# A change to a kernel

A Trainium2 kernel in Tile. Each change is traced through the code before it is run; then its result is given, and at the end why.

## The inputs

From the reference program:

~~~python
kernel_name = 'mk_macaron_d1_jaxref_r8_867f2d'
_drawn_inputs = setup_inputs
def setup_inputs(seed: int=0):
    np.random.seed(seed)
    _w = jnp.asarray
    def _L0_attn_setup():
        import jax, jax.numpy as jnp
        import numpy as np
        B, L, D = (2, 256, 128)
        H, HD = (16, 64)
        LD = 32
        key = jax.random.key(seed)
        ks = jax.random.split(key, 6)
        s = lambda fan_in: 1.0 / np.sqrt(fan_in)
        x_bld = jax.random.normal(ks[0], (B, L, D), dtype=jnp.float32)
        Wq = jax.random.normal(ks[1], (D, H, HD), dtype=jnp.float32) * s(D)
        Wkv_down = jax.random.normal(ks[2], (D, LD), dtype=jnp.float32) * s(D)
        Wk_up = jax.random.normal(ks[3], (LD, H, HD), dtype=jnp.float32) * s(LD)
        Wv_up = jax.random.normal(ks[4], (LD, H, HD), dtype=jnp.float32) * s(LD)
        Wout = jax.random.normal(ks[5], (H, HD, D), dtype=jnp.float32) * s(H * HD)
        return {'x_bld': x_bld, 'Wq': Wq, 'Wkv_down': Wkv_down, 'Wk_up': Wk_up, 'Wv_up': Wv_up, 'Wout': Wout}
    _L0_attn_in = _L0_attn_setup()
    def _L0_ffn_setup():
        import jax, jax.numpy as jnp
        import numpy as np
        INT4_QMAX = 7.0
        def simulate_quantize_int4(w):
            scale = jnp.max(jnp.abs(w)) / INT4_QMAX
            q = jnp.clip(jnp.round(w / scale), -8.0, 7.0)
            return q * scale
        key = jax.random.key(seed)
        k_x, k_w, k_bias, k_a, k_b = jax.random.split(key, 5)
        d_in, features, rank = (128, 128, 16)
        x = jax.random.normal(k_x, (4, 1024, d_in), dtype=jnp.float32)
        kernel = jax.random.normal(k_w, (d_in, features), dtype=jnp.float32)
        bias = jax.random.normal(k_bias, (features,), dtype=jnp.float32)
        a = jax.random.normal(k_a, (d_in, rank), dtype=jnp.float32) * (1.0 / np.sqrt(d_in))
        b = jax.random.normal(k_b, (rank, features), dtype=jnp.float32) * 0.01
        return {'x': x, 'kernel': kernel, 'bias': bias, 'a': a, 'b': b}
    _L0_ffn_in = _L0_ffn_setup()
    _d = {'L0_attn_x_bld': _L0_attn_in['x_bld'], 'L0_attn_Wq': _L0_attn_in['Wq'], 'L0_attn_Wkv_down': _L0_attn_in['Wkv_down'], 'L0_attn_Wk_up': _L0_attn_in['Wk_up'], 'L0_attn_Wv_up': _L0_attn_in['Wv_up'], 'L0_attn_Wout': _L0_attn_in['Wout'], 'L0_ffn_kernel': _L0_ffn_in['kernel'], 'L0_ffn_bias': _L0_ffn_in['bias'], 'L0_ffn_a': _L0_ffn_in['a'], 'L0_ffn_b': _L0_ffn_in['b']}
    _x0 = _d['L0_attn_x_bld']
    _d['L0_attn_x_bld'] = jax.random.normal(jax.random.fold_in(jax.random.key(seed), 1), (16, 512, 128), dtype=_x0.dtype)
    del _x0
    return _d
def setup_inputs(seed=0):
    import zlib
    import numpy as np
    out = dict(_drawn_inputs(seed))
    spreads = {}
    factors = {'L0_ffn_a': 8.0, 'L0_ffn_b': 8.0}
    for name, (base, spread) in spreads.items():
        noise = np.random.default_rng([zlib.crc32(name.encode()), seed]).standard_normal(out[name].shape)
        drawn = base * np.exp(spread * noise) if base else spread * noise
        out[name] = jnp.asarray(drawn.astype(out[name].dtype))
    for name, factor in factors.items():
        out[name] = (out[name] * factor).astype(out[name].dtype)
    return out
~~~

## The kernel

This version passes the check below. Parts that the changes do not touch are left out, as marked.

~~~python
from contextlib import ExitStack
import concourse.bass as bass
import concourse.tile as tile
from concourse import bass_isa, mybir
from concourse.bass import ts
from concourse.masks import make_causal_mask, make_identity
from concourse._compat import with_exitstack
F32 = mybir.dt.float32
BF16 = mybir.dt.bfloat16
AF = mybir.ActivationFunctionType
ALU = mybir.AluOpType
AX = mybir.AxisListType
PSUM = bass.MemoryType.PSUM
P = 128
EPS = 1e-5
MASK = -1e30
ROUND = 12582912.0
@with_exitstack
def macaron_kernel(
    ctx: ExitStack,
# ... lines 21 to 24 left out
    wk_t: bass.AP,
    wv_t: bass.AP,
    wout: bass.AP,
    ffn_w: bass.AP,
    ffn_bias: bass.AP,
    ffn_a_t: bass.AP,
    ffn_b: bass.AP,
    out: bass.AP,
):
    nc = tc.nc
    B, L, D = x.shape
    LD = wkv.shape[1]
    R = ffn_b.shape[0]
    HD = 64
    H = wq_t.shape[0] // HD
    NT = L // P
    NW = H * HD // P
    HG = P // LD
    NG = H // HG
    assert D == P and NT * P == L and L <= 512 and HG == 4 and H % HG == 0
    scale = HD**-0.5
    assert scale == 0.125
    const = ctx.enter_context(tc.tile_pool(name="const", bufs=1))
# ... lines 48 to 54 stand in the diff
    ps_o = ctx.enter_context(tc.tile_pool(name="ps_o", bufs=1, space=PSUM))
    ps_m = ctx.enter_context(tc.tile_pool(name="ps_m", bufs=1, space=PSUM))
    ctx.enter_context(tc.manual_schedule())
    nc.scalar.preload_act_table_set("natural_log_exp_and_others")
    def load_x(b):
        x_sb = io.tile([P, NT, D], F32, tag="x", name=f"x_{b}")
        nc.sync.dma_start(x_sb, x[b].rearrange("(t p) d -> p t d", p=P))
        return x_sb
    xs = {0: load_x(0)}
    w_sb = const.tile([P, D], F32, tag="w_sb", name="w_sb")
    nc.scalar.dma_start(w_sb, ffn_w)
    a_sb = const.tile([R, D], F32, tag="a_sb", name="a_sb")
    nc.scalar.dma_start(a_sb, ffn_a_t)
    b_sb = const.tile([R, D], F32, tag="b_sb", name="b_sb")
    nc.scalar.dma_start(b_sb, ffn_b)
    bias_sb = const.tile([P, D], F32, tag="bias_sb", name="bias_sb")
    nc.scalar.dma_start(bias_sb, ffn_bias.partition_broadcast(P))
    wkv_sb = const.tile([P, LD], F32, tag="wkv_sb", name="wkv_sb")
    nc.scalar.dma_start(wkv_sb, wkv)
    def load_heads(src, n, name):
        t = const.tile([P, NW, n], F32, tag=name, name=name)
        nc.sync.dma_start(t, src.rearrange("(t p) n -> p t n", p=P))
        return t
    wq_sb = load_heads(wq_t, D, "wq_sb")
    wk_sb = load_heads(wk_t, LD, "wk_sb")
    xs[1] = load_x(1)
    wv_sb = load_heads(wv_t, LD, "wv_sb")
    wo_sb = load_heads(wout, D, "wo_sb")
    ident = const.tile([P, P], F32, tag="ident", name="ident")
    make_identity(nc, ident)
    ones_b = const.tile([P, P], BF16, tag="ones_b", name="ones_b")
    nc.vector.memset(ones_b, 1.0)
    ones_f = const.tile([P, P], F32, tag="ones_f", name="ones_f")
    nc.vector.memset(ones_f, 1.0)
    terms = []
    for k in range(2):
        t3 = const.tile([P, NT, P], BF16, tag=f"terms{k}", name=f"terms{k}")
        nc.vector.memset(t3, 0.0)
        terms.append(t3)
    ident_b = const.tile([P, P], BF16, tag="ident_b", name="ident_b")
    nc.vector.tensor_copy(ident_b, ident)
    eye_b = const.tile([P, LD], BF16, tag="eye_b", name="eye_b")
    for h in range(HG):
        rows = slice(h * LD, (h + 1) * LD)
        nc.vector.tensor_copy(eye_b[rows, :], ident[rows, ts(h, LD)])
    eye2_b = const.tile([P, 2, LD], BF16, tag="eye2_b", name="eye2_b")
    for k in range(2):
        nc.vector.tensor_copy(eye2_b[:, k, :], eye_b)
    mask_w = const.tile([P, NT, P], BF16, tag="mask_w", name="mask_w")
    nc.gpsimd.memset(mask_w, 0.0)
    def masks():
        for h in range(HG):
            rows = slice(h * LD, (h + 1) * LD)
            nc.gpsimd.affine_select(
                mask_w[rows, :, :], mask_w[rows, :, :], pattern=[[-LD, NT], [1, P]],
                compare_op=ALU.is_ge, fill=MASK, base=0, channel_multiplier=-1,
            )
    idle = ps_o.tile([P, 512], F32, tag="o", name="idle")
    def keep_clock(n):
        for _ in range(n):
            nc.tensor.matmul(idle[:, :P], lhsT=ident, rhs=ident, start=True, stop=True)
    def split(v, n, name):
        c = const.tile([P, n], F32, tag=f"{name}_c", name=f"{name}_c")
        hi = const.tile([P, n], F32, tag=f"{name}_hi", name=f"{name}_hi")
        lo = const.tile([P, n], F32, tag=f"{name}_lo", name=f"{name}_lo")
        nc.vector.tensor_scalar(c, v, 4097.0, None, ALU.mult)
        nc.vector.tensor_tensor(hi, c, v, ALU.subtract)
        nc.vector.tensor_tensor(hi, c, hi, ALU.subtract)
        nc.vector.tensor_tensor(lo, v, hi, ALU.subtract)
        return hi, lo
    def divisor(den, name):
        rden = const.tile([P, 1], F32, tag=f"{name}_r", name=f"{name}_r")
        nc.vector.reciprocal(rden, den)
        nden = const.tile([P, 1], F32, tag=f"{name}_n", name=f"{name}_n")
        nc.vector.tensor_scalar(nden, den, -1.0, None, ALU.mult)
        return (rden, *split(nden, 1, f"{name}_sd"))
    def divide(num, den, n, name):
        rden, d_hi, d_lo = den
        q = const.tile([P, n], F32, tag=f"{name}_q", name=f"{name}_q")
        nc.vector.tensor_scalar(q, num, rden, None, ALU.mult)
        q_hi, q_lo = split(q, n, f"{name}_sq")
        rest = const.tile([P, n], F32, tag=f"{name}_e", name=f"{name}_e")
        nc.vector.scalar_tensor_tensor(rest, q_hi, d_hi, num, ALU.mult, ALU.add)
        nc.vector.scalar_tensor_tensor(rest, q_hi, d_lo, rest, ALU.mult, ALU.add)
        nc.vector.scalar_tensor_tensor(rest, q_lo, d_hi, rest, ALU.mult, ALU.add)
        nc.vector.scalar_tensor_tensor(rest, q_lo, d_lo, rest, ALU.mult, ALU.add)
        nc.vector.scalar_tensor_tensor(q, rest, rden, q, ALU.mult, ALU.add)
# ... lines 142 to 145 left out
    w_eff = const.tile([P, D], F32, tag="w_eff", name="w_eff")
    def largest_weight():
        wmax = const.tile([P, 1], F32, tag="wmax", name="wmax")
        nc.vector.tensor_reduce(wmax, w_sb, AX.X, ALU.max, apply_absolute_value=True)
        tp = ps_m.tile([P, 512], F32, tag="m", name="wmax_t")
        nc.tensor.transpose(tp[:1, :P], wmax, ident)
        top = const.tile([1, 1], F32, tag="wtop", name="wtop")
        nc.vector.tensor_reduce(top, tp[:1, :P], AX.X, ALU.max)
        row = const.tile([1, P], F32, tag="wrow", name="wrow")
        nc.vector.tensor_scalar(row, ones_f[:1, :], top, None, ALU.mult)
        tp = ps_m.tile([P, 512], F32, tag="m", name="wrow_t")
        nc.tensor.transpose(tp[:, :1], row, ident[:1, :1])
        wmax_all = const.tile([P, 1], F32, tag="wmax_all", name="wmax_all")
        nc.vector.tensor_copy(wmax_all, tp[:, :1])
        return wmax_all
    def quantised(qscale, ab):
        quant = divide(w_sb, divisor(qscale, "qw"), D, "qw")
        nc.vector.tensor_scalar(quant, quant, ROUND, -ROUND, ALU.add, ALU.add)
        nc.vector.tensor_scalar(quant, quant, 7.0, -8.0, ALU.min, ALU.max)
        nc.vector.tensor_scalar(quant, quant, qscale, None, ALU.mult)
        nc.vector.tensor_tensor(w_eff, ab[:, :D], quant, ALU.add)
        nc.vector.tensor_scalar(w_eff, w_eff, 0.5, None, ALU.mult)
    wqk = const.tile([P, NW, 2, LD], F32, tag="wqk", name="wqk")
    wqk_flat = wqk.rearrange("p t r c -> p (t r c)")
    wqk_ps = ps_s.tile([P, 2, 512], F32, tag="sx", name="wqk_ps")
    def query_weights():
        for t in range(NW):
            for r in range(2):
                rows = slice(r * HD, (r + 1) * HD)
                nc.tensor.matmul(
                    wqk_ps[:, r, ts(t, LD)], lhsT=wq_sb[rows, t, :], rhs=wk_sb[rows, t, :],
                    start=True, stop=True,
                )
    def query_weights_out():
        for r in range(2):
            nc.vector.tensor_scalar(
                wqk[:, :, r, :],
                wqk_ps[:, r, : NW * LD].rearrange("p (t c) -> p t c", c=LD),
                scale, None, ALU.mult,
            )
    wvo = const.tile([P, NG, D], F32, tag="wvo", name="wvo")
    def value_weights():
        for r in range(2):
            rows = slice(r * HD, (r + 1) * HD)
            acc = ps_m.tile([P, 512], F32, tag="m", name=f"wvo_ps{r}")
            for g in range(NG):
                for j in range(r, HG, 2):
                    nc.tensor.matmul(
                        acc[ts(j, LD), ts(g, D)], lhsT=wv_sb[rows, (g * HG + j) // 2, :],
                        rhs=wo_sb[rows, (g * HG + j) // 2, :], start=True, stop=True,
                    )
            for j in range(r, HG, 2):
                nc.vector.tensor_copy(
                    wvo[ts(j, LD), :, :], acc[ts(j, LD), : NG * D].rearrange("p (g d) -> p g d", d=D)
                )
            yield
    wkv4 = const.tile([P, HG, LD], F32, tag="wkv4", name="wkv4")
    wkv4_flat = wkv4.rearrange("p j c -> p (j c)")
    def latent_weights():
        for j in range(HG):
            nc.vector.tensor_copy(wkv4[:, j, :], wkv_sb)
    bias_bc = bias_sb.unsqueeze(1).to_broadcast([P, NT, D])
    def ln_stats(src, name, st, blocks):
        if "stats" not in st:
            st["stats"] = small.tile([P, NT, nc.vector.BN_STATS_DIM], F32, tag="stats", name=f"st_{name}")
            st["mv"] = small.tile([P, NT, 2], F32, tag="mv", name=f"mv_{name}")
        for t in blocks:
            nc.vector.bn_stats(st["stats"][:, t, :], src[:, t, :])
        for t in blocks:
            nc.vector.bn_aggr(st["mv"][:, t, :], st["stats"][:, t, :])
        if blocks[-1] == NT - 1:
            st["v"] = small.tile([P, NT], F32, tag="v", name=f"v_{name}")
            nc.vector.tensor_scalar(st["v"], st["mv"][:, :, 1], EPS, 1.0, ALU.add, ALU.mult)
    def ln_rstd(name, st):
        y = st["y"] = small.tile([P, NT], F32, tag="y", name=f"y_{name}")
        nc.scalar.activation(y, st["v"], AF.Ln)
        nc.scalar.activation(y, y, AF.Exp, scale=-0.5)
    def ln_apply(src, name, st):
        v, y = st["v"], st["y"]
        e = small.tile([P, NT], F32, tag="e", name=f"e_{name}")
        nc.vector.tensor_tensor(e, y, y, ALU.mult)
        nc.vector.tensor_tensor(e, e, v, ALU.mult)
        nc.vector.tensor_scalar(e, e, -0.5, 1.5, ALU.mult, ALU.add)
        nc.vector.tensor_tensor(y, y, e, ALU.mult)
        xn = st["xn"] = act2.tile([P, NT, D], F32, tag="xn", name=f"xn_{name}")
        for t in range(NT):
            nc.vector.tensor_scalar(
                xn[:, t, :], src[:, t, :], st["mv"][:, t, 0:1], st["y"][:, t : t + 1],
                ALU.subtract, ALU.mult,
            )
    def ln_turn(name, st, tag):
        tp = ps_m.tile([P, 512], F32, tag="m", name=f"tp_{name}")
        for t in range(NT):
            nc.tensor.transpose(tp[:, ts(t, P)], st["xn"][:, t, :], ident)
        xnt = st["t"] = act2.tile([P, L], F32, tag=tag, name=f"{tag}_{name}")
        nc.scalar.copy(xnt, tp[:, :L])
    def with_bias(src, name, engine):
# ... lines 243 to 252 stand in the diff
    def front(b, st):
        x_sb = xs.pop(b)
        if b + 2 < B:
            xs[b + 2] = load_x(b + 2)
        na, nb = f"a{b}", f"b{b}"
        a, c = {}, {}
        ln_stats(x_sb, na, a, (0, 1))
# ... lines 260 to 273 stand in the diff
        yield
        ln_stats(x1, nb, c, (2, 3))
        yield
        ln_rstd(nb, c)
        yield
        ln_apply(x1, nb, c)
        yield
        ln_turn(nb, c, "xnt_b")
# ... lines 282 to 482 stand in the diff
        return st["ot"]
    def reciprocals(st, g):
        rec = small.tile([P, HG * L // P], F32, tag="rec", name=f"rec_{st['b']}_{g}")
        nc.vector.reciprocal(rec, st["sums", g])
        recs = dram.tile([HG, L], F32, tag="recs", name=f"recs_{st['b']}_{g}")
        nc.sync.dma_start(recs.rearrange("h n -> (h n)").rearrange("(p n) -> p n", p=P), rec)
        rb = st["rb", g] = act2.tile([P, L], F32, tag="rb", name=f"rb_{st['b']}_{g}", bufs=3)
# ... lines 490 to 502 stand in the diff
                    yp[:, t, :], lhsT=st["ot"][:, g, ts(t, P)], rhs=wvo[:, g, :],
                    start=(g == 0 and t == 0), stop=(g == NG - 1), skip_group_check=True,
                )
        for g in range(NG - 1):
            project(g)
            yield
        project(NG - 1)
        x2 = io.tile([P, NT, D], F32, tag="x2", name=f"x2_{b}")
        stats = small.tile([P, NT, nc.vector.BN_STATS_DIM], F32, tag="stats", name=f"st_c{b}")
        mv = small.tile([P, NT, 2], F32, tag="mv", name=f"mv_c{b}")
        nc.vector.tensor_tensor(x2, yp, st["x1"], ALU.add)
        for t in range(NT):
            nc.vector.bn_stats(stats[:, t, :], x2[:, t, :])
        for t in range(NT):
            nc.vector.bn_aggr(mv[:, t, :], stats[:, t, :])
        v, y, e = (small.tile([P, NT], F32, tag=k, name=f"{k}_c{b}") for k in "vye")
        nc.vector.tensor_scalar(v, mv[:, :, 1], EPS, 1.0, ALU.add, ALU.mult)
        nc.scalar.activation(y, v, AF.Ln)
        nc.scalar.activation(y, y, AF.Exp, scale=-0.5)
        nc.vector.tensor_tensor(e, y, y, ALU.mult)
        nc.vector.tensor_tensor(e, e, v, ALU.mult)
        nc.vector.tensor_scalar(e, e, -0.5, 1.5, ALU.mult, ALU.add)
        nc.vector.tensor_tensor(y, y, e, ALU.mult)
        xn = act2.tile([P, NT, D], F32, tag="xn", name=f"xn_c{b}")
        xnt = act2.tile([P, NT, P], F32, tag="xnt_c", name=f"xnt_c_c{b}")
        tps = ps_s.tile([P, 2, 512], F32, tag="sx", name=f"tp_c{b}")
        fp = ps_o.tile([P, NT, D], F32, tag="o", name=f"fp_c{b}")
        x3 = io.tile([P, NT, D], F32, tag="x3", name=f"x3_c{b}")
        for t in range(NT):
            nc.vector.tensor_scalar(xn[:, t, :], x2[:, t, :], mv[:, t, 0:1], y[:, t : t + 1], ALU.subtract, ALU.mult)
        nc.vector.tensor_tensor(x2, x2, bias_bc, ALU.add)
        for t in range(NT):
            nc.tensor.transpose(tps[:, t // 2, ts(t % 2, P)], xn[:, t, :], ident)
        for u in range(2):
            nc.scalar.copy(xnt[:, ts(u, 2), :], tps[:, u, : 2 * P].rearrange("p (t n) -> p t n", n=P))
        for t in range(NT):
            nc.tensor.matmul(fp[:, t, :], lhsT=xnt[:, t, :], rhs=w_eff, start=True, stop=True)
        for u in range(2):
            nc.vector.tensor_tensor(x3[:, ts(u, 2), :], fp[:, ts(u, 2), :], x2[:, ts(u, 2), :], ALU.add)
            queue = nc.scalar if u else nc.sync
# ... lines 543 to 552 stand in the diff
    next(first)
    next(first)
    next(first)
    wmax_all = largest_weight()
    qscale = divide(wmax_all, seven, 1, "qs")
    query_weights()
    nc.vector.tensor_scalar(bias_sb, bias_sb, 0.5, None, ALU.mult)
    next(first)
    next(first)
    ab = ps_m.tile([P, 512], F32, tag="m", name="ab")
    nc.tensor.matmul(ab[:, :D], lhsT=a_sb, rhs=b_sb, start=True, stop=True)
    quantised(qscale, ab)
    keep_clock(14)
    next(first)
    next(first)
    next(first)
    next(first)
    next(first)
    query_weights_out()
    latent_weights()
    keep_clock(16)
    next(first)
    next(first)
    next(first)
# ... lines 577 to 584 stand in the diff
            todo.setdefault(base + x, []).append(gen)
    plan(first, 0, FIRST_STEPS)
    for b in range(1, B):
# ... lines 588 to 623 stand in the diff
    L0_attn_x_bld, L0_attn_Wq, L0_attn_Wkv_down, L0_attn_Wk_up, L0_attn_Wv_up, L0_attn_Wout,
    L0_ffn_kernel, L0_ffn_bias, L0_ffn_a, L0_ffn_b,
):
    import numpy as np
    import concourse.bacc as bacc
    from concourse.bass_utils import run_bass_kernel_spmd
    def heads_first(w):
        w = np.asarray(w)
        return w.reshape(w.shape[0], -1).T
    wout = np.asarray(L0_attn_Wout)
    bias = np.asarray(L0_ffn_bias)
    ins = {
        "x": L0_attn_x_bld,
        "wq_t": heads_first(L0_attn_Wq),
        "wkv": L0_attn_Wkv_down,
        "wk_t": heads_first(L0_attn_Wk_up),
        "wv_t": heads_first(L0_attn_Wv_up),
        "wout": wout.reshape(-1, wout.shape[2]),
        "ffn_w": L0_ffn_kernel,
        "ffn_bias": bias.reshape(1, -1),
        "ffn_a_t": np.asarray(L0_ffn_a).T,
        "ffn_b": L0_ffn_b,
# ... lines 646 to 648 left out
    for name, a in ins.items():
        a = np.ascontiguousarray(a)
        arrays[f"in_{name}_dram"] = a
        args.append(
            nc.dram_tensor(f"in_{name}_dram", a.shape, mybir.dt.from_np(a.dtype), kind="ExternalInput").ap()
        )
    shape = arrays["in_x_dram"].shape
    args.append(nc.dram_tensor("out_0_dram", shape, F32, kind="ExternalOutput").ap())
# ... lines 657 to 660 left out
~~~

## The check

Each version is built for the chip and then run in the instruction-level simulator with its race detector on. The run must end, and the outputs must be finite and agree with the reference within bounds. A version can fail by a data race, a semaphore race, a deadlock, NaN or inf, wrong values, a read of memory that it has not written, or a refusal by the build. The simulator fills memory that was never written with NaN and refuses most reads of bytes that still belong to an earlier tile. Tile gives a tile its slot at its first write; tiles of one tag take their slots in the order in which the code first writes them, while other ready work may be reordered; a deadlock over slots is found when the kernel is built.

## Change 1, to the kernel above

~~~diff
--- before.py
+++ after.py
@@ -48,7 +48,7 @@
     small = ctx.enter_context(tc.tile_pool(name="small", bufs=6))
     io = ctx.enter_context(tc.tile_pool(name="io", bufs=3))
     act2 = ctx.enter_context(tc.tile_pool(name="act2", bufs=2))
-    probs = ctx.enter_context(tc.tile_pool(name="probs", bufs=5))
+    probs = ctx.enter_context(tc.tile_pool(name="probs", bufs=2))
     dram = ctx.enter_context(tc.tile_pool(name="dram", bufs=4, space=bass.MemoryType.DRAM))
     ps_s = ctx.enter_context(tc.tile_pool(name="ps_s", bufs=2, space=PSUM))
     ps_t = ctx.enter_context(tc.tile_pool(name="ps_t", bufs=1, space=PSUM))
@@ -243,10 +243,15 @@
         xb = act2.tile([P, NT, D], F32, tag="xb", name=f"xb_{name}")
         engine.tensor_tensor(xb, src, bias_bc, ALU.add)
         return xb
+    def product(dst, w, mv, start=True, stop=True):
+        for h in range(HG):
+            nc.tensor.matmul(
+                dst[ts(h, LD), :], lhsT=w[:, ts(h, LD)], rhs=mv, start=start, stop=stop, skip_group_check=True
+            )
     def ffn(xnt, xb, name, tag, bufs):
         fp = ps_m.tile([P, NT, D], F32, tag="m", name=f"fp_{name}")
         for t in range(NT):
-            nc.tensor.matmul(fp[:, t, :], lhsT=xnt[:, ts(t, P)], rhs=w_eff, start=True, stop=True)
+            product(fp[:, t, :], xnt[:, ts(t, P)], w_eff)
         dst = io.tile([P, NT, D], F32, tag=tag, name=f"{tag}_{name}", bufs=bufs)
         nc.vector.tensor_tensor(dst, fp, xb, ALU.add)
         return dst
@@ -260,14 +265,18 @@
         yield
         ln_stats(x_sb, na, a, (2, 3))
         yield
+        if b:
+            xb = with_bias(x_sb, na, nc.gpsimd)
+            yield
         ln_rstd(na, a)
         yield
         ln_apply(x_sb, na, a)
         yield
         ln_turn(na, a, "xnt")
         yield
-        xb = with_bias(x_sb, na, nc.gpsimd if b else nc.vector)
-        yield
+        if not b:
+            xb = with_bias(x_sb, na, nc.vector)
+            yield
         x1 = st["x1"] = ffn(a["t"], xb, na, "x1", 6)
         yield
         ln_stats(x1, nb, c, (0, 1))
@@ -282,201 +291,239 @@
         xnt = c["t"]
         yield
         mp = ps_m.tile([P, 512], F32, tag="m", name=f"kt_ps_{b}")
-        nc.tensor.matmul(mp[:, :L], lhsT=wkv4_flat, rhs=xnt, start=True, stop=True)
+        product(mp[:, :L], wkv4_flat, xnt)
         kt = st["kt"] = act2.tile([P, L], F32, tag="kt", name=f"kt_{b}", bufs=3)
         nc.vector.tensor_copy(kt, mp[:, :L])
         yield
         qt = st["qt"] = act2.tile([P, NG, L], F32, tag="qt", name=f"qt_{b}", bufs=3)
         def query(g, mp):
-            nc.tensor.matmul(mp, lhsT=wqk_flat[:, ts(g, P)], rhs=xnt, start=True, stop=True)
+            product(mp, wqk_flat[:, ts(g, P)], xnt)
             nc.scalar.copy(qt[:, g, :], mp)
         if b:
             query(0, ps_m.tile([P, L], F32, tag="m", name=f"qt_ps_{b}_0"))
         else:
             query(0, ps_t.tile([P, 2, 512], F32, tag="tx", name=f"qt_ps_{b}_0")[:, 0, :])
         yield
+        query(1, ps_m.tile([P, L], F32, tag="m", name=f"qt_ps_{b}_1"))
+        yield
         mp = ps_m.tile([P, NT, LD], F32, tag="m", name=f"lat_ps_{b}")
         for t in range(NT):
-            nc.tensor.matmul(mp[:, t, :], lhsT=xnt[:, ts(t, P)], rhs=wkv_sb, start=True, stop=True)
+            product(mp[:, t, :], xnt[:, ts(t, P)], wkv_sb)
         lat = st["lat"] = act2.tile([P, NT, LD], F32, tag="lat", name=f"lat_{b}", bufs=3)
         nc.vector.tensor_copy(lat, mp)
         yield
-        for g in range(1, NG):
+        for g in range(2, NG):
             query(g, ps_m.tile([P, L], F32, tag="m", name=f"qt_ps_{b}_{g}"))
             yield
-    FRONT_STEPS = (-14, -13, -12, -8.5, -7, -2, 2, 4, 5, 6, 9.5, 11, 12, 14, 16, 18, 20, 22)
-    FIRST_STEPS = (1, 2, 6, 14)
-    SECOND_STEPS = (0, 0, 1, 1.5, 3, 3, 4, 5, 6, 7, 7.5, 9, 10, 12, 16, 18, 20, 22)
-    TAIL_STEPS = (4, 6, 8, 10, 16, 17, 18, 21.5, 22, 23, 24)
-    LAST_STEPS = (-4, -2, 0, 2, 2, 3, 4, 4.5, 6, 7, 8)
+    FRONT_STEPS = (-4, -3, -3, -2, 0.5, 1, 4, 5, 6, 6, 7.5, 9, 13, 14, 16, 17, 20, 23)
+    FIRST_STEPS = (1, 2, 7, 9)
+    SECOND_STEPS = (0, 0, 0, 1, 2.5, 3, 4, 5, 6, 6, 7.5, 8, 13, 14, 16, 17, 20, 23)
+    TAIL_STEPS = (5, 6, 7, 9, 10, 11, 12, 13.5, 15, 17, 19)
+    LAST_STEPS = (2, 3, 4, 4, 5, 5, 6, 6.5, 8, 8, 9)
     def tail(b, st):
         x2 = io.tile([P, NT, D], F32, tag="x2", name=f"x2_{b}")
+        c, nm = {}, f"c{b}"
         for t in range(NT):
             yp = ps_m.tile([P, D], F32, tag="m", name=f"yp_{b}_{t}")
             for g in range(NG):
-                nc.tensor.matmul(
-                    yp, lhsT=st["ot"][:, g, ts(t, P)], rhs=wvo[:, g, :],
-                    start=(g == 0), stop=(g == NG - 1),
-                )
+                product(yp, st["ot"][:, g, ts(t, P)], wvo[:, g, :], g == 0, g == NG - 1)
             nc.vector.tensor_tensor(x2[:, t, :], yp, st["x1"][:, t, :], ALU.add)
             yield
-        c, nm = {}, f"c{b}"
-        ln_stats(x2, nm, c, (0, 1))
-        yield
+            if t == 2:
+                ln_stats(x2, nm, c, (0, 1))
+                yield
         ln_stats(x2, nm, c, (2, 3))
         yield
         ln_rstd(nm, c)
         yield
         ln_apply(x2, nm, c)
         yield
+        ln_turn(nm, c, "xnt_c")
+        yield
         xb = with_bias(x2, nm, nc.gpsimd if b < B - 2 else nc.vector)
-        yield
-        ln_turn(nm, c, "xnt_c")
         yield
         x3 = ffn(c["t"], xb, nm, "x3", 3)
         nc.sync.dma_start(out[b].rearrange("(t p) d -> p t d", p=P), x3)
         yield
-    S_CHUNKS = (((3, 0),), ((1, 0), (0, 256)), ((2, 0),))
-    T_CHUNKS = (((0, 0, 256, 0), (1, 128, 128, 256)), ((0, 256, 256, 0), (1, 256, 256, 256)),
-                ((2, 256, 256, 0), (3, 384, 128, 256)))
-    T_COLS = (384, 512, 384)
-    def s_parts(sc, st, g, c, pair):
+    STEP = [(k, u, p) for u, k in ((0, 0), (0, 1), (0, 2), (1, 0), (1, 1)) for p in (0, 1)]
+    T_BLOCKS = (((0, 0, 512, 0),), ((3, 384, 128, 0), (1, 128, 384, P)))
+    def s_parts(sc, st, g, kind, u, pair):
         small_, large = [], []
+        diag = (sc[:, :, 384:].unsqueeze(2), sc[:, :, 256:].rearrange("p k (d n) -> p k d n", d=2),
+                sc.rearrange("p k (u n) -> p k u n", u=2)[:, :, :, P:])[kind]
         for s in range(NT):
             for k in range(2):
-                h = 2 * pair + k
-                rows = ts(h, LD)
-                if len(S_CHUNKS[c]) == 2:
-                    dst = sc[:, k, 128:384].rearrange("p (u n) -> p u n", u=2)[:, :, ts(s, LD)]
-                    eye = eye2_b[rows, :, :]
-                else:
-                    d = S_CHUNKS[c][0][0] * P
-                    dst = sc[:, k, d + s * LD : d + (s + 1) * LD]
-                    eye = eye_b[rows, :]
-                small_.append((dst, mask_w[rows, s, :], eye, s == 0, False))
-        for i, col in S_CHUNKS[c]:
-            for k0 in range(0, (i + 1) * P, 256):
-                n = min(256, (i + 1) * P - k0)
-                for k in range(2):
-                    rows = ts(2 * pair + k, LD)
-                    large.append((sc[:, k, col + k0 : col + k0 + n], st["qt"][rows, g, ts(i, P)],
-                                  st["kt"][rows, k0 : k0 + n], False, True))
-        return small_, large
-    def t_parts(sc, st, g, c, pair):
-        small_, large = [], []
-        for n_, (j, q0, n, col) in enumerate(T_CHUNKS[c]):
-            for k in range(2):
-                h = 2 * pair + k
-                small_.append((sc[:, k, col : col + n], ones_b[h * LD : h * LD + 3, :],
-                               st["rows", g][h * LD : h * LD + 3, q0 : q0 + n], n_ == 0, n_ == 1))
+                rows = ts(2 * pair + k, LD)
+                small_.append((diag[:, k, :, ts(s, LD)], mask_w[rows, s, :],
+                               eye2_b[rows, : diag.shape[2], :], s == 0, False))
+        for i, v, col in (((3, u, 0),), ((2, u, 0), (0, u, 384)), ((1, 0, 0), (1, 1, 256)))[kind]:
+            n = (i + 1) * P
             for k in range(2):
                 rows = ts(2 * pair + k, LD)
-                large.append((sc[:, k, col : col + n], st["kt"][rows, ts(j, P)],
-                              st["qt"][rows, g, q0 : q0 + n], False, n_ == 0))
-        return small_[:2], large + small_[2:]
-    def burst(s_unit, t_unit, odd):
+                large.append((sc[:, k, col : col + n], st["qt"][rows, g + v, ts(i, P)], st["kt"][rows, :n],
+                              False, True))
+        return small_, large
+    def t_parts(sc, st, g, kind, u, pair):
+        small_, large = [], []
+        for k in range(2):
+            h = 2 * pair + k
+            rows = ts(h, LD)
+            bank = sc[:, k, :]
+            if kind < 2:
+                for n_, (j, q0, n, col) in enumerate(T_BLOCKS[kind]):
+                    small_.append((bank[:, col : col + n], ones_b[h * LD : h * LD + 3, :],
+                                   st["rows", g + u][h * LD : h * LD + 3, q0 : q0 + n], n_ == 0, False))
+                    large.append((bank[:, col : col + n], st["kt"][rows, ts(j, P)],
+                                  st["qt"][rows, g + u, q0 : q0 + n], False, True))
+            else:
+                both = bank.rearrange("p (b u n) -> p u b n", b=2, u=2)
+                for v in range(2):
+                    small_.append((both[:, v], ones_b[h * LD : h * LD + 3, :],
+                                   st["rows", g + v][h * LD : h * LD + 3, 256:].rearrange("p (b n) -> p b n", b=2),
+                                   v == 0, False))
+                large.append((both, st["kt"][rows, ts(2, P)],
+                              st["qt"][rows, g : g + 2, 256:].rearrange("p u (b n) -> p u b n", b=2), False, True))
+        half = len(small_) // 2
+        small_ = [x for two in zip(small_[:half], small_[half:]) for x in two]
+        half = len(large) // 2
+        return small_, [x for two in zip(large[:half], large[half:]) for x in two]
+    def probabilities(st, g, kind):
+        if ("pt", kind, g) not in st:
+            st["pt", kind, g] = probs.tile(
+                [P, 2, 4, 2, P], F32, tag=f"pt{kind}", name=f"pt{kind}_{st['b']}_{g}", bufs=1 if kind == 2 else 2
+            )
+        return st["pt", kind, g]
+    def burst(s_at, t_at, r):
+        kind, u, pair = STEP[r]
         lists = []
-        if t_unit:
-            st, g, c, pair = t_unit
-            pool, tag = (ps_s, "sx") if odd and not s_unit else (ps_t, "tx")
-            tx = pool.tile([P, 2, 512], F32, tag=tag, name=f"tx_{st['b']}_{g}_{c}_{pair}")
-            lists.append(t_parts(tx, *t_unit))
-        if s_unit:
-            st, g, c, pair = s_unit
-            sx = ps_s.tile([P, 2, 512], F32, tag="sx", name=f"sx_{st['b']}_{g}_{c}_{pair}")
-            lists.append(s_parts(sx, *s_unit))
-        for kind in range(2):
-            seqs = [x[kind] for x in lists]
+        if t_at:
+            st, g = t_at
+            pool, tag = (ps_s, "sx") if r % 2 and not s_at else (ps_t, "tx")
+            tx = pool.tile([P, 2, 512], F32, tag=tag, name=f"tx_{st['b']}_{g}_{r}")
+            lists.append(t_parts(tx, st, g, kind, u, pair))
+        if s_at:
+            st, g = s_at
+            sx = ps_s.tile([P, 2, 512], F32, tag="sx", name=f"sx_{st['b']}_{g}_{r}")
+            lists.append(s_parts(sx, st, g, kind, u, 1 - pair))
+        for size in range(2):
+            seqs = [x[size] for x in lists]
             for i in range(0, max(map(len, seqs), default=0), 2):
                 for seq in seqs:
                     for dst, w, mv, first, last in seq[i : i + 2]:
                         nc.tensor.matmul(dst, lhsT=w, rhs=mv, start=first, stop=last, skip_group_check=True)
-        if s_unit:
-            st, g, c, pair = s_unit
+        if s_at:
+            st, g = s_at
             if ("nmax", g) not in st:
-                st["nmax", g] = small.tile([P, NT, HG], F32, tag="nmax", name=f"nmax_{st['b']}_{g}")
-            for i, col in S_CHUNKS[c]:
+                st["nmax", g] = small.tile([P, 2, NT, HG], F32, tag="nmax", name=f"nmax_{st['b']}_{g}")
+            nmax = st["nmax", g]
+            heads = ts(1 - pair, 2)
+            if kind < 2:
+                for i, col in (((3, 0),), ((2, 0), (0, 384)))[kind]:
+                    nc.vector.tensor_reduce(
+                        nmax[:, u, i, heads], sx[:, :, col : col + (i + 1) * P], AX.X, ALU.max, negate=True
+                    )
+            else:
                 nc.vector.tensor_reduce(
-                    st["nmax", g][:, i, ts(pair, 2)], sx[:, :, col : col + (i + 1) * P], AX.X, ALU.max,
-                    negate=True,
+                    nmax[:, :, 1, heads], sx.rearrange("p k (u n) -> p u k n", u=2), AX.X, ALU.max, negate=True
                 )
-        if t_unit:
-            st, g, c, pair = t_unit
-            if pair == 0:
-                st["pt", g, c] = probs.tile([P, HG, 512], F32, tag="pt", name=f"pt_{st['b']}_{g}_{c}")
-            pt = st["pt", g, c][:, ts(pair, 2), :]
-            n = T_COLS[c]
-            nc.scalar.activation(pt[:, :, :n], tx[:, :, :n], AF.Exp)
-            if c != 1:
-                diag = pt.rearrange("p h (u n) -> p h u n", u=2)[:, :, :, :P]
-                nc.gpsimd.affine_select(
-                    diag, diag, pattern=[[0, 2], [0, 2], [1, P]], compare_op=ALU.is_ge, fill=0.0,
-                    base=0, channel_multiplier=-1,
-                )
-    def maxima(st, g, k):
-        t3 = terms[k].rearrange("p i (h c) -> p i h c", c=LD)
-        left = st["nmax", g]
-        for r in range(3):
-            nc.gpsimd.tensor_copy(t3[:, :, :, r], left)
-            if r < 2:
-                rest = small.tile([P, NT, HG], F32, tag=f"rest{r}", name=f"rest{r}_{st['b']}_{g}")
-                nc.gpsimd.tensor_tensor(rest, left, t3[:, :, :, r], ALU.subtract)
+        if t_at:
+            st, g = t_at
+            pt = probabilities(st, g + (u if kind < 2 else 0), kind)[:, pair]
+            nc.scalar.activation(
+                pt.rearrange("p b k n -> p k b n"), tx.rearrange("p k (b n) -> p k b n", n=P), AF.Exp
+            )
+            diag = pt[:, : (1 if kind == 0 else 2)].rearrange("p b k n -> p (b k) n")
+            nc.gpsimd.affine_select(
+                diag, diag, pattern=[[0, diag.shape[1]], [1, P]], compare_op=ALU.is_ge,
+                fill=0.0, base=0, channel_multiplier=-1,
+            )
+    def maxima(st, g, u):
+        t3 = terms[u].rearrange("p i (h c) -> p i h c", c=LD)
+        left = st["nmax", g][:, u]
+        for k in range(3):
+            nc.gpsimd.tensor_copy(t3[:, :, :, k], left)
+            if k < 2:
+                rest = small.tile([P, NT, HG], F32, tag=f"rest{k}", name=f"rest{k}_{st['b']}_{g + u}")
+                nc.gpsimd.tensor_tensor(rest, left, t3[:, :, :, k], ALU.subtract)
                 left = rest
-    def maxima_t(st, g, k):
-        tp = ps_m.tile([P, NT, P], F32, tag="m", name=f"mt_{st['b']}_{g}")
+    def maxima_t(st, g, u):
+        tp = ps_m.tile([P, NT, P], F32, tag="m", name=f"mt_{st['b']}_{g + u}")
         for i in range(NT):
-            for h in range(HG):
-                nc.tensor.matmul(tp[ts(h, LD), i, :], lhsT=terms[k][:, i, ts(h, LD)], rhs=ident_b, start=True, stop=True)
-        rows = st["rows", g] = act2.tile([P, NT * P], BF16, tag="rows", name=f"rows_{st['b']}_{g}", bufs=3)
-        nc.scalar.copy(rows, tp.rearrange("p i q -> p (i q)"))
-    def add_blocks(st, g, c, pair):
-        n = 256 if c == 1 else P
+            product(tp[:, i, :], terms[u][:, i, :], ident_b)
+        rows = st["rows", g + u] = act2.tile([P, L], BF16, tag="rows", name=f"rows_{st['b']}_{g + u}", bufs=4)
+        nc.vector.tensor_copy(rows, tp.rearrange("p i q -> p (i q)"))
+    def add_01(st, g, pair):
         if pair == 0:
-            st["both", g, c] = probs.tile([P, HG, n], F32, tag=f"both{n}", name=f"both_{st['b']}_{g}_{c}", bufs=2 if c == 1 else 3)
-        heads = ts(pair, 2)
-        pt = st["pt", g, c][:, heads, :]
-        q = 256 - n
-        nc.gpsimd.tensor_tensor(st["both", g, c][:, heads, :], pt[:, :, q : q + n], pt[:, :, 256 : 256 + n], ALU.add)
-    def values(st, g, c):
-        half = 0 if c == 0 else 1
-        if c < 2:
-            st["o_ps"] = ps_o.tile([P, 512], F32, tag="o", name=f"o_{st['b']}_{g}_{half}")
-        o_ps, pt = st["o_ps"], st["pt", g, c]
-        parts = [(0, st["lat"][:, j, :], pt[:, :, col : col + n], q0 - 256 * half) for j, q0, n, col in T_CHUNKS[c]]
-        if direct(st, g):
-            parts += [(256, ones_f[:, :LD], src, q) for _, _, src, q in parts]
-        else:
-            both = st["both", g, c]
-            if c != 1:
-                parts.append((256, ones_f[:, :LD], pt[:, :, :P], 0))
-            parts.append((256, ones_f[:, :LD], both, 256 - both.shape[2]))
-        for n_, (col, w, src, q) in enumerate(parts):
-            n = src.shape[2]
+            st["b01", g] = probs.tile([P, 2, 3, 2, P], F32, tag="b01", name=f"b01_{st['b']}_{g}")
+        nc.gpsimd.tensor_tensor(
+            st["b01", g][:, pair], st["pt", 0, g][:, pair, 1:], st["pt", 1, g][:, pair, 1:], ALU.add
+        )
+    def add_23(st, g, u):
+        both = st["b23", g + u] = probs.tile([P, 2, 2, P], F32, tag="b23", name=f"b23_{st['b']}_{g + u}", bufs=1)
+        nc.gpsimd.tensor_tensor(both, st["pt", 2, g][:, :, 2 + u], st["pt", 1, g + u][:, :, 0], ALU.add)
+    PIECES = {"0a": ((0, 0, 2, 0, 0),), "0b": ((0, 2, 4, 0, 256),), "1a": ((1, 1, 3, 1, 128),),
+              "1b": ((1, 3, 4, 1, 384), (1, 0, 1, 3, 384)), "2": ((2, 0, 4, 2, 256),)}
+    def pieces(st, g, u, which):
+        for kind, lo, hi, j, q in PIECES[which]:
+            if kind < 2:
+                tile_ = st["pt", kind, g + u][:, :, lo:hi]
+            else:
+                tile_ = st["pt", 2, g].rearrange("p r (b u) k n -> p r u b k n", u=2)[:, :, u]
+            yield [tile_[:, h // 2, :, h % 2, :] for h in range(HG)], j, q, P * tile_.shape[2]
+    def values(st, g, u, *parts):
+        if parts[0] == "0a":
+            st["o_ps", u] = ps_o.tile([P, 512], F32, tag="o", name=f"o_{st['b']}_{g + u}")
+        o_ps = st["o_ps", u]
+        for which in parts:
+            for heads, j, q, n in pieces(st, g, u, which):
+                for h in range(HG):
+                    nc.tensor.matmul(
+                        o_ps[ts(h, LD), q : q + n].rearrange("p (b n) -> p b n", n=P),
+                        lhsT=st["lat"][:, j, :], rhs=heads[h],
+                        start=which == "0a", stop=True, skip_group_check=True,
+                    )
+        if parts[-1] == "2":
+            st["osb", g + u] = act2.tile([P, L], F32, tag="osb", name=f"osb_{st['b']}_{g + u}", bufs=4)
+            nc.scalar.copy(st["osb", g + u], o_ps)
+    def sums(st, g, u):
+        b, g1 = st["b"], g + u
+        s_ps = ps_o.tile([P, 512], F32, tag="o", name=f"s_{b}_{g1}")
+        tiles = ((st["pt", 0, g1][:, :, :1], 0), (st["b01", g1], P), (st["pt", 2, g][:, :, u : u + 1], 256),
+                 (st["b23", g1].unsqueeze(2), 384))
+        for n_, (tile_, q) in enumerate(tiles):
             for h in range(HG):
                 nc.tensor.matmul(
-                    o_ps[ts(h, LD), col + q : col + q + n], lhsT=w, rhs=src[:, h, :],
-                    start=(c < 2 and n_ == 0), stop=(c != 1), skip_group_check=True,
+                    s_ps[ts(h, LD), q : q + P * tile_.shape[2]].rearrange("p (b n) -> p b n", n=P),
+                    lhsT=ones_f[:, :LD], rhs=tile_[:, h // 2, :, h % 2, :],
+                    start=n_ == 0, stop=True, skip_group_check=True,
                 )
-        if c == 1:
-            return
-        if direct(st, g):
-            outputs(st, g, half)
-            return
-        if half == 0:
-            st["osb", g] = act2.tile([P, 2, 512], F32, tag="osb", name=f"osb_{st['b']}_{g}", bufs=4)
-        nc.scalar.copy(st["osb", g][:, half, :], o_ps)
-        if half:
-            sums = dram.tile([HG, 2, 256], F32, tag="sums", name=f"sums_{st['b']}_{g}")
-            for h in range(HG):
-                nc.sync.dma_start(sums[h : h + 1], st["osb", g][h * LD : h * LD + 1, :, 256:])
-            st["sums", g] = small.tile([P, HG * L // P], F32, tag="sum", name=f"sum_{st['b']}_{g}")
-            nc.sync.dma_start(st["sums", g], sums.rearrange("h u n -> (h u n)").rearrange("(p n) -> p n", p=P))
+        ssb = act2.tile([P, L], F32, tag="ssb", name=f"ssb_{b}_{g1}", bufs=3)
+        nc.scalar.copy(ssb, s_ps)
+        sums_d = dram.tile([HG, L], F32, tag="sums", name=f"sums_{b}_{g1}")
+        for h in range(HG):
+            nc.sync.dma_start(sums_d[h : h + 1], ssb[h * LD : h * LD + 1, :])
+        st["sums", g1] = small.tile([P, HG * L // P], F32, tag="sum", name=f"sum_{b}_{g1}")
+        nc.sync.dma_start(st["sums", g1], sums_d.rearrange("h n -> (h n)").rearrange("(p n) -> p n", p=P))
     def direct(st, g):
         return st["b"] == B - 1 and g >= NG - 2
-    def outputs(st, g, half):
-        rec = act2.tile([P, 256], F32, tag="late", name=f"late_{g}_{half}")
-        nc.vector.reciprocal(rec, st["o_ps"][:, 256:])
-        nc.vector.tensor_tensor(turned(st)[:, g, ts(half, 256)], st["o_ps"][:, :256], rec, ALU.mult)
+    def outputs(st, g, u, half, bank):
+        g1 = g + u
+        p0, p1, p2 = st["pt", 0, g1], st["pt", 1, g1], st["pt", 2, g].rearrange("p r (b u) k n -> p r u b k n", u=2)[:, :, u]
+        if half == 0:
+            parts = [(p0[:, :, :2], 0, 0), (p1[:, :, 1:2], 1, P)]
+        else:
+            parts = [(p0[:, :, 2:], 0, 0), (p1[:, :, 2:], 1, 0), (p2, 2, 0), (p1[:, :, :1], 3, P)]
+        for col, first in ((0, True), (256, False)):
+            for n_, (tile_, j, q) in enumerate(parts):
+                for h in range(HG):
+                    nc.tensor.matmul(
+                        bank[ts(h, LD), col + q : col + q + P * tile_.shape[2]].rearrange("p (b n) -> p b n", n=P),
+                        lhsT=ones_f[:, :LD] if col else st["lat"][:, j, :], rhs=tile_[:, h // 2, :, h % 2, :],
+                        start=first and n_ == 0, stop=True, skip_group_check=True,
+                    )
+        rec = act2.tile([P, 256], F32, tag="late", name=f"late_{g1}_{half}")
+        nc.vector.reciprocal(rec, bank[:, 256:])
+        nc.vector.tensor_tensor(turned(st)[:, g1, ts(half, 256)], bank[:, :256], rec, ALU.mult)
     def turned(st):
         if "ot" not in st:
             st["ot"] = act2.tile([P, NG, L], F32, tag="ot", name=f"ot_{st['b']}")
@@ -490,13 +537,10 @@
         for h in range(HG):
             nc.sync.dma_start(rb[ts(h, LD), :], recs[h : h + 1, :].partition_broadcast(LD))
     def normalise(st, g):
-        nc.gpsimd.tensor_tensor(
-            turned(st)[:, g, :].rearrange("p (u n) -> p u n", u=2), st["osb", g][:, :, :256],
-            st["rb", g].rearrange("p (u n) -> p u n", u=2), ALU.mult,
-        )
+        nc.gpsimd.tensor_tensor(turned(st)[:, g, :], st["osb", g], st["rb", g], ALU.mult)
     def last_tail(st):
         b = st["b"]
-        yp = ps_m.tile([P, NT, D], F32, tag="m", name=f"yp_{b}")
+        yp = ps_s.tile([P, 2, 512], F32, tag="sx", name=f"yp_{b}")[:, 0, :].rearrange("p (t d) -> p t d", d=D)
         def project(g):
             for t in range(NT):
                 nc.tensor.matmul(
@@ -543,10 +587,9 @@
             queue.dma_start(out[b].rearrange("(t p) d -> p t d", p=P)[:, ts(u, 2), :], x3[:, ts(u, 2), :])
         yield
     states = [{"b": b} for b in range(B)]
-    groups = [(states[b], g) for b in range(B) for g in range(NG)]
+    groups = [(states[b], g) for b in range(B) for g in range(0, NG, 2)]
     N = len(groups)
-    STEPS = 6
-    LAG = 10
+    STEPS = len(STEP)
     first = front(0, states[0])
     masks()
     keep_clock(6)
@@ -577,8 +620,8 @@
     next(first)
     def at(n):
         return groups[n] if 0 <= n < N else None
-    WINDOW = NG * STEPS
-    LAST = N * STEPS + LAG
+    WINDOW = NG // 2 * STEPS
+    LAST = (N + 1) * STEPS
     todo = {}
     def plan(gen, base, steps):
         for x in steps:
@@ -588,36 +631,60 @@
         plan(front(b, states[b]), (b - 1) * WINDOW, SECOND_STEPS if b == 1 else FRONT_STEPS)
     for b in range(B - 1):
         plan(tail(b, states[b]), (b + 2) * WINDOW, LAST_STEPS if b == B - 2 else TAIL_STEPS)
-    plan(value_weights(), 0, (21, 23))
+    plan(value_weights(), 0, (25, 26))
     plan(last_tail(states[B - 1]), LAST, (0, 0, 1, 1))
+    VALUES = {3: (0, "0a"), 4: (0, "0b"), 5: (0, "1a"), 6: (0, "1b"), 7: (0, "2"), 9: (1, "0a"),
+              0: (1, "0b"), 1: (1, "1a", "1b", "2")}
     for step in range(LAST + 2):
         slot, r = divmod(step, STEPS)
-        t_slot, t_r = divmod(step - LAG, STEPS)
-        s_at, t_at = at(slot), at(t_slot)
-        pair = r % 2
+        s_at, t_at, p_at, n_at = (at(slot - k) for k in range(4))
+        def parts(when):
+            gens = todo.pop(when, ())
+            for gen in gens:
+                next(gen, None)
+            return bool(gens)
+        parts(step - 0.5)
+        if s_at and r == 6:
+            maxima(*s_at, 0)
+        if t_at and r == 0:
+            maxima(*t_at, 1)
         if s_at or t_at:
-            for gen in todo.pop(step - 0.5, ()):
-                next(gen, None)
-            burst((*s_at, r // 2, 1 - pair) if s_at else None, (*t_at, t_r // 2, pair) if t_at else None, pair)
-        m_at, p_at, n_at = at(slot - 1), at(t_slot - 1), at(t_slot - 2)
-        if m_at and r == 0:
-            maxima(*m_at, slot % 2)
+            burst(s_at, t_at, r)
         if t_at and not direct(*t_at):
-            add_blocks(*t_at, t_r // 2, pair)
-        if t_r == 1 and p_at:
-            values(*p_at, 2)
-        if t_r == 4 and p_at and not direct(*p_at):
-            reciprocals(*p_at)
-        if t_r == 3 and n_at and not direct(*n_at):
-            normalise(*n_at)
-        if t_at and t_r in (3, 5):
-            values(*t_at, t_r // 2 - 1)
-        if m_at and r == 1:
-            maxima_t(*m_at, slot % 2)
-        parts = todo.pop(step, ())
-        for gen in parts:
-            next(gen, None)
-        if not t_at and not parts:
+            st, g = t_at
+            kind, u, pair = STEP[r]
+            if kind == 1:
+                add_01(st, g + u, pair)
+            if r == 5:
+                add_23(st, g, 0)
+            if r == 9:
+                add_23(st, g, 1)
+        for at_, when_r, when_n, u in ((p_at, 1, None, 0), (p_at, None, 4, 0), (p_at, 6, None, 1), (n_at, None, 1, 1)):
+            if at_ and not direct(*at_):
+                st, g = at_
+                if r == when_r:
+                    reciprocals(st, g + u)
+                if r == when_n:
+                    normalise(st, g + u)
+        if s_at and r == 8:
+            maxima_t(*s_at, 0)
+        if t_at and r == 2:
+            maxima_t(*t_at, 1)
+        some = r in (3, 9) and parts(step)
+        if r in VALUES:
+            u, *which = VALUES[r]
+            at_ = t_at if r > 2 else p_at
+            if at_ and not direct(*at_):
+                values(*at_, u, *which)
+        for at_, when, u in ((t_at, 8, 0), (p_at, 2, 1)):
+            if at_ and r == when and not direct(*at_):
+                sums(*at_, u)
+        if t_at and direct(*t_at) and r in (5, 7):
+            outputs(*t_at, 0, r // 7, ps_o.tile([P, 512], F32, tag="o", name=f"o_last_{r}"))
+        if p_at and direct(*p_at):
+            bank = ps_t.tile([P, 2, 512], F32, tag="tx", name="o_last_t")[:, 0, :] if r else ps_o.tile([P, 512], F32, tag="o", name="o_last_o")
+            outputs(*p_at, 1, r, bank)
+        if not parts(step) and not some and not t_at:
             keep_clock(1)
     assert not todo
 def kernel(
~~~

### Trace

1. The diff, hunk by hunk.
- `probs` goes from 5 buffers to 2.
- `product` splits a matmul into four 32-row outputs; `ffn`, kt, query and lat use it.
- `front` moves `xb` for b > 0, computes `query(1)` before lat, and gets new step tables.
- `tail` has its stats moved and uses `product`.
- `S_CHUNKS`/`T_CHUNKS` become `STEP` (10 entries) and `T_BLOCKS`. Tags pt0, pt1 and b01 have 2 slots; pt2 and b23 have 1.
- `maxima`, `values`, `sums`, `outputs` and `normalise` take the group pair (g, u). New tag ssb; osb becomes [P, L]; rows has 4 slots.
- `last_tail` moves `yp` from `ps_m` to `ps_s`.
- `groups` steps by 2, `LAST = (N + 1) * STEPS`, and the main loop gets new call times.

2. Space. pt0 and pt1 take 2 × 8192 B each, pt2 8192, b01 2 × 6144, b23 2048: 55296 B. Before: 5 × 8192 + 2 × 4096 + 3 × 2048 = 55296 B. osb falls by 8 KiB, ssb adds 6 KiB, rows adds 1 KiB and nmax 384 B. The sum does not grow. PSUM stays at 4 + 2 + 1 + 1 = 8 banks.

3. Does `product` disturb accumulation? Each output is one 32-partition quadrant. The Trainium skill's PSUM page says that a starting matmul clears bits over its bank and the quadrants it writes. In `tail`, every quadrant starts at g == 0 and accumulates for g = 1..3. In `ffn`, block t+1's start clears bits of block t, which needs no further accumulation, and data is kept.

4. S scores. `STEP` is (0,0,0), (0,0,1), (1,0,0), (1,0,1), (2,0,0), (2,0,1), (0,1,0), (0,1,1), (1,1,0), (1,1,1). Kind 0 holds i=3, with its diagonal at column 384. Kind 1 holds i=2 at 0..383 and i=0 at 384, diagonals at 256 and 384. Kind 2 holds i=1 for both groups, diagonals at 128 and 384. The three `diag` views name exactly those. The first small write starts and clears the bank; later writes overwrite clear columns and add on set ones. nmax for u=0 is complete after r=5, and `maxima(*s_at, 0)` comes at r=6. u=1 is complete after r=9, and is read at the next r=0.

5. T side. `maxima_t` for u=0 at r=8 precedes its use at the next r=0. u=1 at r=2 precedes kind 2 at r=4, which reads `st["rows", g + v]` for both. The bank layout for kind 2 is (b u n), so pt2 blocks 0 and 1 are query block 256 for the two groups: the masked `pt[:, :2]` is right. For kind 1, blocks 0 and 1 are the diagonals of keys 3 and 1. All match.

6. Sums and values. b01 adds blocks 1..3 of keys 0 and 1. b23 adds pt2 block 2+u (query 384, key 2) and pt1 block 0 (query 384, key 3). `sums` therefore covers 0, 128..511, 256 and 384 correctly. `PIECES` covers keys 0 to 3 likewise: "1a" is 128..383, "1b" is 384 plus key 3, "2" is 256..511. Only "0a" starts.

7. Can a single slot wedge? pt2 is written at r=4; its last readers are `values` at r=1 and `sums` at r=2 of the next slot, before its next r=4. b23 is written at r=5 and read at r=8, written at r=9 and read at the next r=2. pt0 for the next pair at r=0 follows the u=0 sums at r=8; its u=1 readers end at r=2, before r=6. pt1 readers end at r=6 (u=0) and the next r=1 (u=1), ahead of rewrites at r=2 and r=8. In `ps_o`, o is used r=3..7, s at r=8, o for u=1 from r=9 to r=1, s at r=2. `keep_clock` runs in the loop only while `t_at` is empty, before any o tile. No cycle shows.

8. Generators. `front` has 18 yields for 18 table entries; for b=0, 14 `next(first)` calls precede the 4 in `FIRST_STEPS`. `query(1)` at step 1 precedes kind 2 at step 4; q2 and q3 arrive by base 23, before their slot at 30. `tail` has 11 yields for 11 entries.

9. When is `ot` ready for ordinary tails? The u=1 normalise runs on `n_at = at(slot - 3)` at r=1. For b=14, pair g=2 is index 29, slot 32, step 321. `LAST_STEPS` begins at 2: (14+2) × 20 + 2 = 322. This one closes, by a single step.

10. Same question for b=15. N = 32, so LAST = 330. Index 31 (g=2) is direct: `outputs` fills ot group 2 at steps 325 and 327, group 3 at 330 and 331. Index 30 (g=0) is not direct. It is `p_at` in slot 32: group 0 is normalised at 324, and reciprocals for group 1 run at 326. It is `n_at` in slot 33, and `(n_at, None, 1, 1)` fires at r=1, so `normalise(st, 1)` is issued at step 331.

11. What does the last tail do by then? `plan(last_tail(states[B - 1]), LAST, (0, 0, 1, 1))` puts the generator twice in `todo[330]`. `parts(330)` runs `next` twice. The body has no yield before `for g in range(NG - 1): project(g); yield`, so the two calls run `project(0)` and `project(1)`. `project(1)` reads `st["ot"][:, 1, ts(t, P)]` at step 330. The only writer of `ot_15[:, 1, :]` is the `normalise` of step 331, later in program order.

12. Could an order be added that saves it? Tile tracks dependencies from accesses in the order traced, so the later normalise becomes a write after the read. The ot tag has two slots; `ot_15` takes the slot of `ot_13`. Its group 1 bytes have not been written by `ot_15`, so they still belong to that older tile. The read is of another tile's data.

13. The remaining end accesses. `project(2)` at 331 follows 325 and 327. `project(3)` follows `outputs` at 330 and 331, called before `parts`. yp and tps use the two sx slots, fp the o slot. These hold.

14. Weighing: layouts, slots and PSUM groups hold. One certain fault on every schedule is the projection of group 1 of the last batch, issued a step before the normalise that produces it. The forecast is a refused read of bytes still owned by an earlier tile; wrong values would be its consequence if the read were let through.

Verdict before the run: it reads memory that it has not written, or goes out of bounds (chance of passing: 4 in 100).

### Result

The version read memory that it had not written, or went out of bounds.

~~~text
RuntimeError: Attempt to read data for sbuf tensor ot_15_17586 (id: 1343) accessed memory that's potentially conflicting with
  - ot_13_15588 (line 529, id: 1207)
~~~

## Trying a fix

Steps 10 to 12 found it: the refused read of `ot_15` is the projection of group 1 at step 330, before its `normalise` at 331. Those bytes still belong to `ot_13`, the tile listed with line 529. The second `next` must move to step 331.

~~~diff
--- before.py
+++ after.py
@@ -633,5 +633,5 @@
         plan(tail(b, states[b]), (b + 2) * WINDOW, LAST_STEPS if b == B - 2 else TAIL_STEPS)
     plan(value_weights(), 0, (25, 26))
-    plan(last_tail(states[B - 1]), LAST, (0, 0, 1, 1))
+    plan(last_tail(states[B - 1]), LAST, (0, 1, 1, 1))
     VALUES = {3: (0, "0a"), 4: (0, "0b"), 5: (0, "1a"), 6: (0, "1b"), 7: (0, "2"), 9: (1, "0a"),
               0: (1, "0b"), 1: (1, "1a", "1b", "2")}
~~~

At step 331 `normalise` and `outputs` both precede `parts(step)`, so groups 1, 2 and 3 are written before their projections. Group 0 was normalised at 324. One entry stays at 330, so no `keep_clock` writes the old `idle` tile. Four entries still exhaust the generator, and no tile grows. The main risk is a second fault that the refused read hid, since nothing after it has run. Chance of passing: 86 in 100.

The patched version passed the check.

The pass confirms that one moved entry closes the refused read; its single hunk was tested alone, though the patched version was not run on a chip. It cures the fault: `project(1)` now follows the `normalise` that writes its operand. It gives up only the place of `project(1)` ahead of the calls of step 331, and nothing of the regrouping. No other printed place needs mending. "Exhaust the generator" means reaching its final `yield`.

## Why change 1 failed

The order of emission decides the case: dependency tracking follows program order, so a producer traced after its reader cannot feed it.

The same `plan` line stands in the passing kernel. There `STEPS` was 6 and `LAG` 10, and the last non-direct group was normalised at `LAST` - 3, so advancing the tail twice at `LAST` was safe. Grouping in pairs moved that producer to `LAST` + 1 and left the line unchanged.

A chip would be harmed (not run): the projection would take batch 13's values for group 1.

The trace in hindsight. Steps 10 to 12 decided it, and they hold. One detail of step 1 is false: `normalise` does not take the pair (g, u); it keeps `def normalise(st, g)` and is called with `g + u`. Nothing later rests on it. The recount agrees: 55296 B on both sides, 18 and 11 yields, batch 14's normalise at 321 against its tail at 322. The patched version shows that the layouts, slots and PSUM groups closed in steps 3 to 9 and 13 hold in the simulator; a PSUM hazard on the chip is not settled by that. The fourteenth `next(first)` of step 8 is printed as context in the diff.

To carry over. When a hand-made schedule changes its step length or grouping, compute for the last batch the step of every producer and of the first reader of what it writes, since the final stage can read a group before its producer is issued.
